# A change to a kernel

A Trainium2 kernel in Tile for eight cores. Each change is traced through the code before it is run; then its result is given, and at the end why.

## The inputs

From the reference program:

~~~python
kernel_name = 'mk_seq_postln_d1_jaxref_r8_28d2cb'
~~~

The reference program's inputs, by name, type and shape, before any split over the cores:

~~~text
L0_attn_x: bfloat16 [4, 1024, 128]
L0_attn_W_Q: bfloat16 [128, 128]
L0_attn_W_K: bfloat16 [128, 128]
L0_attn_W_V: bfloat16 [128, 128]
L0_attn_W_O: bfloat16 [128, 128]
L0_ffn_Wg: bfloat16 [128, 8]
L0_ffn_bg: bfloat16 [8]
L0_ffn_W1: bfloat16 [8, 128, 512]
L0_ffn_b1: bfloat16 [8, 512]
L0_ffn_W2: bfloat16 [8, 512, 128]
L0_ffn_b2: bfloat16 [8, 128]
~~~

## The kernel

This version passes the check below.

~~~python
import numpy as np
from contextlib import ExitStack
from concourse import bass, mybir
from concourse.masks import make_identity
BF = mybir.dt.bfloat16
F32 = mybir.dt.float32
A = mybir.AluOpType
F = mybir.ActivationFunctionType
AX = mybir.AxisListType
B, S, D, H, DK, E, HID = 4, 1024, 128, 16, 8, 8, 512
NQ = 512
SC = 1.0 / float(np.sqrt(8.0))
def input_shard_spec():
    return {"L0_attn_x": (("core_a", "core_b"), None, None)}
def _bf16(a):
    import ml_dtypes
    return np.ascontiguousarray(a.astype(np.float32)).astype(ml_dtypes.bfloat16)
def _tables():
    theta = 1.0 / 10000.0 ** (np.arange(0, DK, 2, dtype=np.float32) / DK)
    ang = np.arange(S, dtype=np.float32)[None, :] * theta.astype(np.float32)[:, None]
    cos, sin = np.cos(ang), np.sin(ang)
    cos8 = np.concatenate([cos, cos], 0)
    sin8 = np.concatenate([-sin, sin], 0)
    ktab = np.tile(np.concatenate([cos8, cos8, sin8, sin8], 0), (4, 1))
    qfull = np.tile(np.concatenate([cos8, sin8, cos8, sin8], 0), (4, 1))
    per = np.zeros((2, 128, NQ + 64), np.float32)
    rowid = np.zeros((2, 128, 4), np.float32)
    for p in range(2):
        q = np.arange(NQ)
        rows = 4 * (q // 2) + 2 * p + q % 2
        per[p, :, :256] = qfull[:, rows[:256]]
        per[p, :, 256:320] = rows[None, :64] >= np.arange(128)[:, None]
        per[p, :, 320:] = qfull[:, rows[256:]]
        rowid[p] = rows.reshape(4, 128).T
    return _bf16(ktab), _bf16(per), rowid
class K:
    pass
def kernel(tc, ins, outs):
    nc = tc.nc
    x = ins["L0_attn_x"]
    out = outs[0]
    ktab_np, per_np, rowid_np = _tables()
    ktab_d = nc.inline_tensor(ktab_np, name="ktab")
    per_d = nc.inline_tensor(per_np, name="pertab")
    rowid_d = nc.inline_tensor(rowid_np, name="rowidtab")
    st = ExitStack()
    with st:
        cp = st.enter_context(tc.sbuf_pool(name="const", bufs=1))
        wp = st.enter_context(tc.sbuf_pool(name="work", bufs=3))
        pa = st.enter_context(tc.psum_pool(name="pacc", bufs=2))
        att = ExitStack()
        pp = att.enter_context(tc.psum_pool(name="ps", bufs=3))
        cache = {}
        def acc_tile(shape, dt, name):
            return pa.tile(shape, dt, name=name, tag="acc")
        def ct(shape, dt, name):
            if name not in cache:
                cache[name] = cp.tile(shape, dt, name=name)
            return cache[name]
        ET = mybir.EngineType
        st.enter_context(tc.manual_schedule(engines={ET.PE, ET.DVE, ET.Activation}))
        par_pe = nc.tensor.partition_id() % 2
        wqk = cp.tile([128, 2, D], BF, name="wqk")
        xk = cp.tile([128, 8, D], BF, name="xk")
        xkv = x[0].rearrange("(t s) d -> s t d", s=128)
        nc.sync.dma_start(xk[:, 0:4, :], xkv[:, 0:4, :])
        nc.scalar.dma_start(wqk[:, 0, :], ins["L0_attn_W_Q"][:, :])
        nc.scalar.dma_start(wqk[:, 1, :], ins["L0_attn_W_K"][:, :])
        pid = nc.sync.partition_id()
        par = pid % 2
        ktab = cp.tile([128, S], BF, name="ktabs")
        per = cp.tile([128, NQ + 64], BF, name="per")
        nc.sync.dma_start(per[:, 0:320], per_d[bass.ds(par, 1), :, 0:320].rearrange("o a b -> (o a) b"))
        nc.scalar.dma_start(ktab[:, 0:512], ktab_d[:, 0:512])
        wv = cp.tile([128, D], BF, name="wv")
        nc.sync.dma_start(wv[:], ins["L0_attn_W_V"][:, :])
        nc.sync.dma_start(xk[:, 4:8, :], xkv[:, 4:8, :])
        nc.sync.dma_start(ktab[:, 512:1024], ktab_d[:, 512:1024])
        nc.sync.dma_start(per[:, 320:576], per_d[bass.ds(par, 1), :, 320:576].rearrange("o a b -> (o a) b"))
        wo = cp.tile([128, D], BF, name="wo")
        nc.sync.dma_start(wo[:], ins["L0_attn_W_O"][:, :])
        xq = cp.tile([128, 2, 2, D], BF, name="xq")
        xv = x[0].rearrange("(h k p m) d -> p k h (m d)", h=2, p=2, m=2)
        nc.sync.dma_start(xq[:].rearrange("k h m d -> k h (m d)"), xv[bass.ds(par, 1)].rearrange("o k h f -> (o k) h f"))
        rowid = cp.tile([128, 4], F32, name="rowid")
        nc.sync.dma_start(rowid[:], rowid_d[bass.ds(par, 1)].rearrange("o a b -> (o a) b"))
        wg = cp.tile([128, E], BF, name="wg")
        nc.sync.dma_start(wg[:], ins["L0_ffn_Wg"][:, :])
        wgr0 = cp.tile([128, E], BF, name="wgr0")
        nc.sync.dma_start(wgr0[:], ins["L0_ffn_Wg"][0:1, :].rearrange("a b -> (a b)").partition_broadcast(128))
        b2 = cp.tile([E, D], BF, name="b2")
        nc.sync.dma_start(b2[:], ins["L0_ffn_b2"][:, :])
        w1 = cp.tile([128, E, HID], BF, name="w1")
        nc.sync.dma_start(w1[:], ins["L0_ffn_W1"][:, :, :].rearrange("e f h -> f e h"))
        w1r0 = cp.tile([128, E, HID], BF, name="w1r0")
        nc.sync.dma_start(w1r0[:], ins["L0_ffn_W1"][:, 0, :].partition_broadcast(128))
        w2 = cp.tile([128, E, 4, D], BF, name="w2")
        nc.sync.dma_start(w2[:], ins["L0_ffn_W2"][:, :, :].rearrange("e (c h) f -> h e c f", h=128))
        ident = cp.tile([128, 128], BF, name="ident")
        make_identity(nc, ident[:])
        va = cp.tile([128, 8, H, 9], BF, name="va")
        nc.gpsimd.memset(va[:, :, :, 8], 1.0)
        odd_bufs = []
        for g in range(4):
            ob = cp.tile([128, 2, 4, 128], BF, name=f"odd{g}")
            nc.gpsimd.memset(ob[:, :, :, 0:64], 0.0)
            odd_bufs.append(ob)
        onec = cp.tile([128, 1], BF, name="onec")
        nc.gpsimd.memset(onec[:], 1.0)
        mhalf = cp.tile([128, 2], F32, name="mhalf")
        nc.gpsimd.memset(mhalf[:], -0.5)
        iot = cp.tile([128, 2, E], F32, name="iot")
        nc.gpsimd.iota(iot[:], pattern=[[0, 2], [1, E]], base=0, channel_multiplier=0, allow_small_or_imprecise_dtypes=True)
        mask = per[:, 256:320]
        x1h, x1l = [], []
        for part in range(2):
            th = cp.tile([128, 2, 128], BF, name=f"x1h{part}")
            nc.gpsimd.memset(th[:, :, 0:1], 1.0)
            tl = cp.tile([128, 2, 128], BF, name=f"x1l{part}")
            nc.gpsimd.memset(tl[:, :, 0:1], 0.0)
            x1h.append(th)
            x1l.append(tl)
        wgd = cp.tile([128, E], F32, name="wgd")
        wgh = cp.tile([128, E], BF, name="wgh")
        wgl = cp.tile([128, E], BF, name="wgl")
        nc.gpsimd.tensor_tensor(wgd[:], wg[:], wgr0[:], op=A.subtract)
        nc.gpsimd.tensor_copy(wgh[:], wgd[:])
        nc.gpsimd.tensor_tensor(wgl[:], wgd[:], wgh[:], op=A.subtract)
        nc.gpsimd.dma_start(wgh[0:1], ins["L0_ffn_bg"][:][None, :])
        pq = cp.tile([128, H, 2, 2, 8], BF, name="pq")
        pk = cp.tile([128, H, 2, 2, 8], BF, name="pk")
        idv = ident[:].rearrange("d (h e) -> d h e", e=8)
        wqp0 = cp.tile([128, 2, 128], BF, name="wqp0")
        wqpr = cp.tile([128, 2, 384], BF, name="wqpr")
        xT = cp.tile([128, S], BF, name="xT")
        wvT = cp.tile([128, 128], BF, name="wvT")
        woT = cp.tile([128, 128], BF, name="woT")
        q2 = cp.tile([128, 4, NQ], BF, name="q2")
        k2 = cp.tile([128, 4, S], BF, name="k2")
        xTq = xT[:].rearrange("d (k p m) -> d k p m", p=2, m=2)
        def build_perm(a, b):
            for r in range(2):
                nc.vector.tensor_copy(pq[:, a:b, r, 0, :], idv[:, a:b])
                nc.vector.tensor_copy(pq[:, a:b, r, 1, 0:4], idv[:, a:b, 4:8])
                nc.vector.tensor_copy(pq[:, a:b, r, 1, 4:8], idv[:, a:b, 0:4])
            for r in range(2):
                nc.vector.tensor_copy(pk[:, a:b, 0, r, :], idv[:, a:b])
                nc.vector.tensor_copy(pk[:, a:b, 1, r, 0:4], idv[:, a:b, 4:8])
                nc.vector.tensor_copy(pk[:, a:b, 1, r, 4:8], idv[:, a:b, 0:4])
        def pad_weights(ps, a, b, dst):
            for i, pm in enumerate((pq, pk)):
                nc.tensor.matmul(ps, lhsT=wqk[:, i, :], rhs=pm[:, a:b].rearrange("d h a b e -> d (h a b e)"), start=True, stop=True) if False else \
                    nc.tensor.matmul(ps[:, i, 0:32 * (b - a)], lhsT=wqk[:, i, :], rhs=pm[:, a:b].rearrange("d h a b e -> d (h a b e)"), start=True, stop=True)
            nc.scalar.copy(dst[:], ps[:, :, 0:32 * (b - a)])
        def xtrans(h):
            ps = acc_tile([128, 4, 128], BF, "xT_ps")
            for t in range(4):
                nc.tensor.transpose(ps[:, t, :], xk[:, 4 * h + t, :], ident[:])
            nc.vector.tensor_copy(xT[:, h * 512:(h + 1) * 512], ps[:].rearrange("d t s -> d (t s)"))
        def wtrans(dst, src, copy):
            ps = acc_tile([128, 128], BF, "wt_ps")
            nc.tensor.transpose(ps[:], src[:], ident[:])
            copy(dst[:], ps[:])
        def wpad(i, g):
            return wqp0[:, i, :] if g == 0 else wqpr[:, i, (g - 1) * 128:g * 128]
        def project(g, h):
            if g == 0 and h == 0:
                ps = pp.tile([128, 2, 512], F32, name="pj", tag="sc")
            def kk():
                pk_ = ps[:, 1, :] if g == 0 and h == 0 else acc_tile([128, 512], F32, "pjk")[:]
                nc.tensor.matmul(pk_, lhsT=wpad(1, g), rhs=xT[:, h * 512:(h + 1) * 512], start=True, stop=True)
                nc.vector.tensor_tensor(k2[:, g, h * 512:(h + 1) * 512], pk_, ktab[:, h * 512:(h + 1) * 512], op=A.mult)
            def qq():
                pq_ = ps[:, 0, 0:256] if g == 0 and h == 0 else acc_tile([128, 256], F32, "pjq")[:]
                nc.tensor.matmul(pq_.rearrange("p (k o m) -> p k o m", o=1, m=2), lhsT=wpad(0, g),
                                 rhs=xTq[:, 128 * h:128 * h + 128, bass.ds(par_pe, 1), :],
                                 start=True, stop=True)
                nc.vector.tensor_tensor(q2[:, g, h * 256:(h + 1) * 256], pq_, per[:, h * 320:h * 320 + 256], op=A.mult)
            if g == 0 and h == 0:
                qq()
                kk()
            else:
                kk()
                qq()
        def vproj(h, copy):
            ps = acc_tile([128, 4, 128], F32, "pv")
            for t in range(4):
                tt = 4 * h + t
                nc.tensor.matmul(ps[:, t, :], lhsT=xT[:, tt * 128:(tt + 1) * 128], rhs=wvT[:], start=True, stop=True)
            copy(va[:, 4 * h:4 * h + 4, :, 0:8], ps[:].rearrange("s t (h e) -> s t h e", e=8))
        o = cp.tile([128, 4, 128], BF, name="o")
        rz = cp.tile([128, 2, 2, H], F32, name="rz")
        class Acc:
            def __init__(self, part):
                self.t = None
                self.part = part
            def pv(self, lhsT, t, c, h):
                first = self.t is None
                if first:
                    self.t = acc_tile([128, 2, H, 9], F32, f"acc{self.part}")
                nc.tensor.matmul(self.t[:, c, h, :], lhsT=lhsT, rhs=va[:, t, h, :],
                                 start=first, stop=True, skip_group_check=True)
            def normalize(self):
                part = self.part
                nc.vector.reciprocal(rz[:, part], self.t[:, :, :, 8])
                nc.vector.tensor_tensor(o[:, 2 * part:2 * part + 2, :].rearrange("p c (j e) -> p c j e", e=8),
                                        self.t[:, :, :, 0:8],
                                        rz[:, part].unsqueeze(3).broadcast_to([128, 2, H, 8]), op=A.mult)
        def pair(acc, g, pieces, masked):
            base = 2 * acc.part
            sc = [pp.tile([128, 2, 512], F32, name="sc", tag="sc") for _ in range(2)]
            for (t, co, qo, n) in pieces:
                for j in range(4):
                    nc.tensor.matmul(sc[j // 2][:, j % 2, co:co + n],
                                     lhsT=k2[32 * j:32 * j + 32, g, t * 128:(t + 1) * 128],
                                     rhs=q2[32 * j:32 * j + 32, g, qo:qo + n],
                                     start=True, stop=True)
            res = []
            for jp in range(2):
                pt = wp.tile([128, 2, 512], BF, name="pt", bufs=6)
                nc.scalar.activation(pt[:], sc[jp][:], F.Exp, scale=SC)
                def msk(pt=pt):
                    v = pt[:].rearrange("p j (a b) -> p j a b", b=128)[:, :, 0:4:3, 0:64]
                    mv = mask.rearrange("p (a b c) -> p a b c", a=1, b=1).broadcast_to([128, 2, 2, 64])
                    nc.vector.tensor_tensor(v, v, mv, op=A.mult)
                def fin(pt=pt, jp=jp):
                    for (t, co, qo, n) in pieces:
                        for c in range(n // 128):
                            for jj in range(2):
                                acc.pv(pt[:, jj, co + c * 128:co + c * 128 + 128], t, qo // 128 + c - base, 4 * g + 2 * jp + jj)
                res.append((msk if masked else None, fin))
            return res
        def odd_pair(acc, gp):
            part = acc.part
            sc = [pp.tile([128, 2, 512], F32, name="sco", tag="sc") for _ in range(2)]
            for gg in range(2):
                for i in range(2):
                    t = 4 * part + 2 * i + 1
                    for j in range(4):
                        nc.tensor.matmul(sc[j // 2][:, j % 2, gg * 128 + 64 * i:gg * 128 + 64 * i + 64],
                                         lhsT=k2[32 * j:32 * j + 32, 2 * gp + gg, t * 128:(t + 1) * 128],
                                         rhs=q2[32 * j:32 * j + 32, 2 * gp + gg, 64 * t:64 * t + 64],
                                         start=True, stop=True)
            res = []
            for jp in range(2):
                pt = odd_bufs[2 * gp + jp]
                v = pt[:, :, :, 64:128]
                nc.scalar.activation(v, sc[jp][:, :, 0:256].rearrange("p j (i c) -> p j i c", i=4), F.Exp, scale=SC)
                def msk(v=v):
                    mv = mask.rearrange("p (a b c) -> p a b c", a=1, b=1).broadcast_to([128, 2, 4, 64])
                    nc.vector.tensor_tensor(v, v, mv, op=A.mult)
                def fin(pt=pt, jp=jp):
                    for gg in range(2):
                        for i in range(2):
                            for jj in range(2):
                                acc.pv(pt[:, jj, 2 * gg + i, :], 4 * part + 2 * i + 1, i, 4 * (2 * gp + gg) + 2 * jp + jj)
                res.append((msk, fin))
            return res
        UA = [(0, 0, 0, 256), (1, 256, 128, 128), (2, 384, 128, 128)]
        UB = [[(0, 0, 256, 256), (1, 256, 256, 256)],
              [(2, 0, 256, 256), (3, 256, 256, 256)],
              [(4, 0, 256, 256), (5, 256, 384, 128), (6, 384, 384, 128)]]
        masks, pvs_ = [], []
        def step(res):
            for m_, f_ in res:
                masks.append(m_)
                pvs_.append(f_)
        def drain(nm, npv):
            while len(masks) > nm:
                f = masks.pop(0)
                if f is not None:
                    f()
            while len(pvs_) > npv:
                pvs_.pop(0)()
        accA, accB = Acc(0), Acc(1)
        build_perm(0, 4)
        xtrans(0)
        pad_weights(acc_tile([128, 2, 128], F32, "wps0"), 0, 4, wqp0)
        build_perm(4, 16)
        project(0, 0)
        pad_weights(pp.tile([128, 2, 512], F32, name="wps", tag="sc"), 4, 16, wqpr)
        step(pair(accA, 0, UA, True))
        wtrans(wvT, wv, nc.vector.tensor_copy)
        project(1, 0)
        vproj(0, nc.vector.tensor_copy)
        drain(1, 3)
        step(pair(accA, 1, UA, True))
        project(2, 0)
        drain(1, 3)
        step(odd_pair(accA, 0))
        project(3, 0)
        drain(1, 3)
        step(pair(accA, 2, UA, True))
        xtrans(1)
        drain(1, 3)
        step(pair(accA, 3, UA, True))
        project(0, 1)
        drain(1, 3)
        step(odd_pair(accA, 1))
        vproj(1, nc.vector.tensor_copy)
        drain(1, 3)
        def prep_w1():
            nc.gpsimd.tensor_tensor(w1[:], w1[:], w1r0[:], op=A.subtract)
            nc.gpsimd.dma_start(w1[0:1], ins["L0_ffn_b1"][:, :][None, :, :])
        prep_w1()
        T = [K(), K()]
        def lnstats(src, nm):
            stt = ct([128, 2, 6], F32, f"st{nm}")
            mv = ct([128, 2, 2], F32, f"mv{nm}")
            rs = ct([128, 2], F32, f"rs{nm}")
            for m in range(2):
                nc.vector.bn_stats(stt[:, m, :], src[:, m, :])
            for m in range(2):
                nc.vector.bn_aggr(mv[:, m, :], stt[:, m, :])
            nc.vector.tensor_scalar(rs[:], mv[:, :, 1], 1e-5, None, op0=A.add)
            nc.gpsimd.tensor_tensor(rs[:], rs[:], mhalf[:], op=A.pow)
            return mv, rs
        def post(part):
            k = T[part]
            n = str(part)
            oT_ps = acc_tile([128, 2, 128], BF, "oT_ps")
            for c in range(2):
                nc.tensor.transpose(oT_ps[:, c, :], o[:, 2 * part + c, :], ident[:])
            oT = ct([128, 256], BF, "oT" + n)
            nc.vector.tensor_copy(oT[:], oT_ps[:].rearrange("p c q -> p (c q)"))
            yield
            oTv = oT[:].rearrange("e (k m) -> e m k", m=2)
            y_ps = acc_tile([128, 2, 128], F32, "y_ps")
            for m in range(2):
                nc.tensor.matmul(y_ps[:, m, :], lhsT=oTv[:, m, :], rhs=woT[:], start=True, stop=True)
            xr = ct([128, 2, 128], F32, "xr" + n)
            nc.vector.tensor_tensor(xr[:], y_ps[:], xq[:, part], op=A.add)
            mv, rs = lnstats(xr, "a" + n)
            yield
            xh, xl = x1h[part], x1l[part]
            for m in range(2):
                nc.vector.tensor_scalar(xh[:, m, 1:128], xr[:, m, 1:128], mv[:, m, 0:1], rs[:, m:m + 1], op0=A.subtract, op1=A.mult)
            yield
            xT_ps = acc_tile([128, 2, 2, 128], BF, "xlT_ps")
            for m in range(2):
                nc.tensor.transpose(xT_ps[:, 0, m, :], xh[:, m, :], ident[:])
            k.x1 = ct([128, 2, 128], F32, "x1" + n)
            for m in range(2):
                nc.vector.tensor_scalar(k.x1[:, m, :], xr[:, m, :], mv[:, m, 0:1], rs[:, m:m + 1], op0=A.subtract, op1=A.mult)
            nc.vector.tensor_tensor(xl[:, :, 1:128], k.x1[:, :, 1:128], xh[:, :, 1:128], op=A.subtract)
            yield
            for m in range(2):
                nc.tensor.transpose(xT_ps[:, 1, m, :], xl[:, m, :], ident[:])
            k.xf = ct([128, 2, 2, 128], BF, "xf" + n)
            nc.vector.tensor_copy(k.xf[:], xT_ps[:])
            yield
            lg_ps = acc_tile([128, 2, E], F32, "lg_ps")
            for m in range(2):
                nc.tensor.matmul(lg_ps[:, m, :], lhsT=k.xf[:, 0, m, :], rhs=wgh[:], start=True, stop=False)
                nc.tensor.matmul(lg_ps[:, m, :], lhsT=k.xf[:, 0, m, :], rhs=wgl[:], start=False, stop=False)
                nc.tensor.matmul(lg_ps[:, m, :], lhsT=k.xf[:, 1, m, :], rhs=wgh[:], start=False, stop=True)
            lg = ct([128, 2, E], F32, "lg" + n)
            nc.vector.tensor_copy(lg[:], lg_ps[:])
            mx = ct([128, 2, 8], F32, "mx" + n)
            ix = ct([128, 2, 8], mybir.dt.uint32, "ix" + n)
            for m in range(2):
                nc.vector.max(mx[:, m, :], lg[:, m, :])
            ex = ct([128, 2, E], F32, "exl" + n)
            th = ct([128, 2, E], F32, "th" + n)
            nc.vector.tensor_tensor(ex[:], lg[:], mx[:, :, 0:1].broadcast_to([128, 2, E]), op=A.subtract)
            nc.scalar.activation(th[:], ex[:], F.Tanh, scale=0.5)
            for m in range(2):
                nc.vector.max_index(ix[:, m, :], mx[:, m, :], lg[:, m, :])
            ixf = ct([128, 2, 2], F32, "ixf" + n)
            nc.vector.tensor_copy(ixf[:], ix[:, :, 0:2])
            yield
            m0 = ct([128, 2, E], F32, "m0" + n)
            m1 = ct([128, 2, E], F32, "m1" + n)
            nc.vector.tensor_tensor(m0[:], iot[:], ixf[:, :, 0:1].broadcast_to([128, 2, E]), op=A.is_equal)
            nc.vector.tensor_tensor(m1[:], iot[:], ixf[:, :, 1:2].broadcast_to([128, 2, E]), op=A.is_equal)
            nc.vector.tensor_tensor(m0[:], m0[:], m1[:], op=A.add)
            nc.vector.tensor_scalar(ex[:], th[:], -1.0, 1.0, op0=A.mult, op1=A.add)
            nc.vector.reciprocal(ex[:], ex[:])
            nc.vector.scalar_tensor_tensor(ex[:], th[:], 1.0, ex[:], op0=A.add, op1=A.mult)
            nc.vector.tensor_tensor(m0[:], m0[:], ex[:], op=A.mult)
            sm = ct([128, 2, 2], F32, "sm" + n)
            nc.vector.tensor_reduce(sm[:, 0, :], ex[:], op=A.add, axis=AX.X)
            nc.vector.tensor_reduce(sm[:, 1, :], m0[:], op=A.add, axis=AX.X)
            den = ct([128, 2], F32, "den" + n)
            nc.vector.scalar_tensor_tensor(den[:], sm[:, 0, :], 1e-8, sm[:, 1, :], op0=A.mult, op1=A.add)
            nc.vector.reciprocal(den[:], den[:])
            k.sel = ct([128, 2, E], F32, "sel" + n)
            nc.vector.tensor_tensor(k.sel[:], m0[:], den[:].unsqueeze(2).broadcast_to([128, 2, E]), op=A.mult)
            selb = ct([128, 2, E], BF, "selb" + n)
            nc.vector.tensor_copy(selb[:], k.sel[:])
            yield
            sT_ps = acc_tile([E, 2, 128], BF, "sT_ps")
            for m in range(2):
                nc.tensor.transpose(sT_ps[:, m, :], selb[:, m, :], ident[:])
            sT = ct([E, 2, 128], BF, "sT" + n)
            nc.vector.tensor_copy(sT[:], sT_ps[:])
            yield
            bb_ps = acc_tile([128, 2, 128], F32, "bb_ps")
            for m in range(2):
                nc.tensor.matmul(bb_ps[:, m, :], lhsT=sT[:, m, :], rhs=b2[:], start=True, stop=True)
            k.ac = ct([128, 2, 128], F32, "ac" + n)
            nc.vector.tensor_tensor(k.ac[:], bb_ps[:], k.x1[:], op=A.add)
        def run(gen, n=99):
            for _ in range(n):
                if next(gen, StopIteration) is StopIteration:
                    break
        post0 = post(0)
        np_ = 0
        for g in range(4):
            for ui, u in enumerate(UB):
                if np_ >= 5:
                    run(post0, 1)
                step(pair(accB, g, u, ui == 2))
                np_ += 1
                if np_ <= 3:
                    project(np_, 1)
                drain(1, 3)
                if np_ == 2:
                    accA.normalize()
                if np_ == 4:
                    wtrans(woT, wo, nc.vector.tensor_copy)
            if g % 2 == 1:
                step(odd_pair(accB, g // 2))
                drain(1, 3)
        run(post0)
        att.close()
        ph = st.enter_context(tc.psum_pool(name="phid", bufs=2, reuse_waits="tile"))
        every = cp.tile([128, 2, 8, 256], BF, name="every")
        ov = out[:, :, :].rearrange("b (h k p m) d -> h k b (p m d)", h=2, p=2, m=2)
        def wsl(w, e, c):
            if isinstance(e, int):
                return w[:, e, c, :] if w is w2 else w[:, e, c]
            v = w[:, bass.ds(e, 1)]
            return v[:, 0, c, :] if w is w2 else v[:, 0, c]
        def w1_mm(part, e, ps=None):
            xf2 = T[part].xf[:, 0].rearrange("f m k -> f (m k)")
            if ps is None:
                ps = ph.tile([128, 4, 256], F32, name="hps", tag="hps")
            for c in range(4):
                nc.tensor.matmul(ps[:, c, :], lhsT=wsl(w1, e, slice(c * 128, (c + 1) * 128)), rhs=xf2, start=True, stop=True)
            return ps
        def gelu(ps, hT=None):
            if hT is None:
                hT = wp.tile([128, 4, 256], BF, name="hT", bufs=4)
            nc.scalar.activation(hT[:], ps[:], F.Gelu_apprx_tanh)
            return hT
        def w2_mm(part, e, hT):
            k = T[part]
            yo = ph.tile([128, 2, 128], F32, name="yo", tag="yo")
            for m in range(2):
                for c in range(4):
                    nc.tensor.matmul(yo[:, m, :], lhsT=hT[:, c, m * 128:(m + 1) * 128], rhs=wsl(w2, e, c), start=(c == 0), stop=(c == 3))
            for m in range(2):
                nc.vector.scalar_tensor_tensor(k.ac[:, m, :], yo[:, m, :], (k.sel[:, m, e:e + 1] if isinstance(e, int) else k.sel[:, m, bass.ds(e, 1)]), k.ac[:, m, :], op0=A.mult, op1=A.add)
        def finish(part):
            fin = cp.tile([128, 2, 128], BF, name=f"fin{part}")
            src = T[part].ac
            mv, rs = lnstats(src, f"b{part}")
            for m in range(2):
                nc.vector.tensor_scalar(fin[:, m, :], src[:, m, :], mv[:, m, 0:1], rs[:, m:m + 1], op0=A.subtract, op1=A.mult)
            with tc.collective(replica_groups=[list(range(8))], shared_outs=[every[:, part]], sems=1) as cc:
                (recv,) = cc.sems
                cc.remote_dma_broadcast_einops(every[:, part], fin[:].rearrange("p m d -> p (m d)"), remote_sem=recv, repeat="R p f -> S p R f")
                cc.wait_inc(recv, 16, acquire=[every[:, part]])
            nc.sync.dma_start(ov[part], every[:, part].rearrange("k (b p) f -> k b (p f)", p=2))
        def slow_attention():
            kid = ct([128, S], F32, "kid")
            nc.gpsimd.iota(kid[:], pattern=[[1, S]], base=0, channel_multiplier=0, allow_small_or_imprecise_dtypes=True)
            k2x = ct([32, H, S], BF, "k2x")
            q2x = ct([32, H, NQ], BF, "q2x")
            k2v = k2x[:].rearrange("r (g j) s -> r g j s", j=4)
            q2v = q2x[:].rearrange("r (g j) s -> r g j s", j=4)
            for j in range(4):
                nc.sync.dma_start(k2v[:, :, j, :], k2[32 * j:32 * j + 32, :, :])
                nc.sync.dma_start(q2v[:, :, j, :], q2[32 * j:32 * j + 32, :, :])
            mb = ct([128, S], F32, "mb")
            ssb = ct([128, S], F32, "ssb")
            pb = ct([128, S], BF, "pb")
            ptb = ct([128, 8, 128], BF, "ptb")
            vh = ct([128, 8, 9], BF, "vh")
            nm = ct([128, 1], F32, "nm")
            rr = ct([128, 1], F32, "rr")
            with tc.For_i(0, H, 1) as h:
                nc.vector.tensor_copy(vh[:], va[:, :, bass.ds(h, 1), :].rearrange("p t o e -> p t (o e)"))
                with tc.For_i(0, 4, 1) as c:
                    nc.vector.tensor_scalar(mb[:], kid[:], rowid[:, bass.ds(c, 1)], -3.0e38, op0=A.is_gt, op1=A.mult)
                    for k0 in range(0, S, 512):
                        sps = acc_tile([128, 512], F32, "s_ps")
                        nc.tensor.matmul(sps[:], lhsT=q2x[:, bass.ds(h, 1), bass.ds(c * 128, 128)].rearrange("r o q -> r (o q)"),
                                         rhs=k2x[:, bass.ds(h, 1), k0:k0 + 512].rearrange("r o q -> r (o q)"), start=True, stop=True)
                        nc.vector.tensor_tensor(ssb[:, k0:k0 + 512], sps[:], mb[:, k0:k0 + 512], op=A.add)
                    nc.vector.tensor_reduce(nm[:], ssb[:], op=A.max, axis=AX.X)
                    nc.vector.tensor_scalar(nm[:], nm[:], -SC, None, op0=A.mult)
                    nc.scalar.activation(pb[:], ssb[:], F.Exp, bias=nm[:], scale=SC)
                    tps = acc_tile([128, 8, 128], BF, "t_ps")
                    for t in range(8):
                        nc.tensor.transpose(tps[:, t, :], pb[:, t * 128:(t + 1) * 128], ident[:])
                    nc.vector.tensor_copy(ptb[:], tps[:])
                    pvs = acc_tile([128, 9], F32, "pv_ps")
                    for t in range(8):
                        nc.tensor.matmul(pvs[:], lhsT=ptb[:, t, :], rhs=vh[:, t, :], start=(t == 0), stop=(t == 7))
                    nc.vector.reciprocal(rr[:], pvs[:, 8:9])
                    nc.vector.tensor_scalar(o[:, bass.ds(c, 1), bass.ds(8 * h, 8)].rearrange("p o e -> p (o e)"), pvs[:, 0:8], rr[:], None, op0=A.mult)
        flag = cp.tile([1, 1], mybir.dt.int32, name="flag")
        def check_flag():
            rzf = rz[:].rearrange("p a c h -> p (a c h)")
            ok1 = cp.tile([128, 64], BF, name="ok1")
            ok2 = cp.tile([128, 64], BF, name="ok2")
            nc.vector.tensor_scalar(ok1[:], rzf, 1e-30, None, op0=A.is_ge)
            nc.vector.scalar_tensor_tensor(ok2[:], rzf, 1e20, ok1[:], op0=A.is_le, op1=A.mult)
            yield
            cps = acc_tile([1, 64], F32, "cnt_ps")
            nc.tensor.matmul(cps[:], lhsT=onec[:], rhs=ok2[:], start=True, stop=True)
            cf = cp.tile([1, 1], F32, name="cntf")
            nc.vector.tensor_reduce(cf[:], cps[:], op=A.add, axis=AX.X)
            nc.vector.tensor_copy(flag[:], cf[:])
        hp, hT = {}, {}
        def expert_step(part, e, n=E):
            k = (part, e)
            hT[k] = gelu(hp[k])
            nxt = (part, e + 1) if e + 1 < E else (part + 1, 0)
            if nxt[0] < 2:
                hp[nxt] = w1_mm(*nxt)
            prv = (part, e - 1) if e > 0 else (part - 1, E - 1)
            if prv[0] >= 0:
                w2_mm(prv[0], prv[1], hT[prv])
        hp[0, 0] = w1_mm(0, 0)
        drain(0, 0)
        accB.normalize()
        hT[0, 0] = gelu(hp[0, 0])
        hp[0, 1] = w1_mm(0, 1)
        chk = check_flag()
        run(chk, 1)
        post1 = post(1)
        run(post1, 1)
        for e in range(1, E):
            expert_step(0, e)
            run(chk, 1)
            run(post1, 1)
        run(post1)
        count = nc.values_load(flag[:], engines=[ET.PE, ET.DVE, ET.Activation, ET.Pool, ET.SP], min_val=0, max_val=8192)
        expert_step(1, 0)
        with tc.If(count < 8192):
            slow_attention()
            run(post(0))
            run(post(1))
            scratch = ph.tile([128, 4, 256], F32, name="hps", tag="hps")
            hx = wp.tile([128, 4, 256], BF, name="hT", bufs=4)
            with tc.For_i(0, E, 1) as e:
                w1_mm(0, e, scratch)
                gelu(scratch, hx)
                w2_mm(0, e, hx)
            w1_mm(1, 0, scratch)
            gelu(scratch, hT[1, 0])
            w1_mm(1, 1, hp[1, 1])
        finish(0)
        for e in range(1, E):
            expert_step(1, e)
        w2_mm(1, E - 1, hT[1, E - 1])
        finish(1)
~~~

## The check

Each version is built for the chip and then run in the instruction-level simulator with its race detector on. The run must end, and the outputs must be finite and agree with the reference within bounds. A version can fail by a data race, a semaphore race, a deadlock, NaN or inf, wrong values, a read of memory that it has not written, or a refusal by the build. The simulator fills memory that was never written with NaN and refuses most reads of bytes that still belong to an earlier tile. Tile gives a tile its slot at its first write; tiles of one tag take their slots in the order in which the code first writes them, while other ready work may be reordered; a deadlock over slots is found when the kernel is built. The race detector takes semaphore waits and drains, with what follows from them, as order. Queue order serves between TensorE's matmuls and transposes, except in the row-tile case below; on another engine it does not order a compute instruction's write after an earlier compute instruction's read, whatever the distance. It also counts as data races, when nothing orders them, two engines on one PSUM bank and 32-partition quadrant, reads included; two matmuls from different row tiles of one tiling mode into one bank and quadrant; and two Pool instructions in which different Q7 cores both read or both write the same 16 partitions, the cores being counted from each operand's start partition. A wait on an engine's compute instruction covers its earlier compute instructions. Most reads of SBUF or PSUM bytes last written under another tensor's name are refused, padding included.

## Change 1, to the kernel above

~~~diff
--- before.py
+++ after.py
@@ -59,6 +59,10 @@
             return cache[name]
         ET = mybir.EngineType
         st.enter_context(tc.manual_schedule(engines={ET.PE, ET.DVE, ET.Activation}))
+        zt = cp.tile([128, 2], BF, name="zt")
+        nc.vector.memset(zt[:], 0.0)
+        zp = acc_tile([2, 2], F32, "zp")
+        nc.tensor.matmul(zp[:], lhsT=zt[:], rhs=zt[:], start=True, stop=True)
         par_pe = nc.tensor.partition_id() % 2
         wqk = cp.tile([128, 2, D], BF, name="wqk")
         xk = cp.tile([128, 8, D], BF, name="xk")
@@ -98,6 +102,19 @@
         nc.sync.dma_start(w2[:], ins["L0_ffn_W2"][:, :, :].rearrange("e (c h) f -> h e c f", h=128))
         ident = cp.tile([128, 128], BF, name="ident")
         make_identity(nc, ident[:])
+        pq = cp.tile([128, H, 2, 2, 8], BF, name="pq")
+        pk = cp.tile([128, H, 2, 2, 8], BF, name="pk")
+        idv = ident[:].rearrange("d (h e) -> d h e", e=8)
+        def build_perm(eng, a, b):
+            for r in range(2):
+                eng.tensor_copy(pq[:, a:b, r, 0, :], idv[:, a:b])
+                eng.tensor_copy(pq[:, a:b, r, 1, 0:4], idv[:, a:b, 4:8])
+                eng.tensor_copy(pq[:, a:b, r, 1, 4:8], idv[:, a:b, 0:4])
+            for r in range(2):
+                eng.tensor_copy(pk[:, a:b, 0, r, :], idv[:, a:b])
+                eng.tensor_copy(pk[:, a:b, 1, r, 0:4], idv[:, a:b, 4:8])
+                eng.tensor_copy(pk[:, a:b, 1, r, 4:8], idv[:, a:b, 0:4])
+        build_perm(nc.gpsimd, 4, 16)
         va = cp.tile([128, 8, H, 9], BF, name="va")
         nc.gpsimd.memset(va[:, :, :, 8], 1.0)
         odd_bufs = []
@@ -127,9 +144,6 @@
         nc.gpsimd.tensor_copy(wgh[:], wgd[:])
         nc.gpsimd.tensor_tensor(wgl[:], wgd[:], wgh[:], op=A.subtract)
         nc.gpsimd.dma_start(wgh[0:1], ins["L0_ffn_bg"][:][None, :])
-        pq = cp.tile([128, H, 2, 2, 8], BF, name="pq")
-        pk = cp.tile([128, H, 2, 2, 8], BF, name="pk")
-        idv = ident[:].rearrange("d (h e) -> d h e", e=8)
         wqp0 = cp.tile([128, 2, 128], BF, name="wqp0")
         wqpr = cp.tile([128, 2, 384], BF, name="wqpr")
         xT = cp.tile([128, S], BF, name="xT")
@@ -138,15 +152,6 @@
         q2 = cp.tile([128, 4, NQ], BF, name="q2")
         k2 = cp.tile([128, 4, S], BF, name="k2")
         xTq = xT[:].rearrange("d (k p m) -> d k p m", p=2, m=2)
-        def build_perm(a, b):
-            for r in range(2):
-                nc.vector.tensor_copy(pq[:, a:b, r, 0, :], idv[:, a:b])
-                nc.vector.tensor_copy(pq[:, a:b, r, 1, 0:4], idv[:, a:b, 4:8])
-                nc.vector.tensor_copy(pq[:, a:b, r, 1, 4:8], idv[:, a:b, 0:4])
-            for r in range(2):
-                nc.vector.tensor_copy(pk[:, a:b, 0, r, :], idv[:, a:b])
-                nc.vector.tensor_copy(pk[:, a:b, 1, r, 0:4], idv[:, a:b, 4:8])
-                nc.vector.tensor_copy(pk[:, a:b, 1, r, 4:8], idv[:, a:b, 0:4])
         def pad_weights(ps, a, b, dst):
             for i, pm in enumerate((pq, pk)):
                 nc.tensor.matmul(ps, lhsT=wqk[:, i, :], rhs=pm[:, a:b].rearrange("d h a b e -> d (h a b e)"), start=True, stop=True) if False else \
@@ -163,25 +168,24 @@
             copy(dst[:], ps[:])
         def wpad(i, g):
             return wqp0[:, i, :] if g == 0 else wqpr[:, i, (g - 1) * 128:g * 128]
-        def project(g, h):
-            if g == 0 and h == 0:
-                ps = pp.tile([128, 2, 512], F32, name="pj", tag="sc")
-            def kk():
-                pk_ = ps[:, 1, :] if g == 0 and h == 0 else acc_tile([128, 512], F32, "pjk")[:]
-                nc.tensor.matmul(pk_, lhsT=wpad(1, g), rhs=xT[:, h * 512:(h + 1) * 512], start=True, stop=True)
-                nc.vector.tensor_tensor(k2[:, g, h * 512:(h + 1) * 512], pk_, ktab[:, h * 512:(h + 1) * 512], op=A.mult)
-            def qq():
-                pq_ = ps[:, 0, 0:256] if g == 0 and h == 0 else acc_tile([128, 256], F32, "pjq")[:]
-                nc.tensor.matmul(pq_.rearrange("p (k o m) -> p k o m", o=1, m=2), lhsT=wpad(0, g),
-                                 rhs=xTq[:, 128 * h:128 * h + 128, bass.ds(par_pe, 1), :],
-                                 start=True, stop=True)
-                nc.vector.tensor_tensor(q2[:, g, h * 256:(h + 1) * 256], pq_, per[:, h * 320:h * 320 + 256], op=A.mult)
-            if g == 0 and h == 0:
-                qq()
-                kk()
-            else:
-                kk()
-                qq()
+        def project_big(g, h):
+            ps = pp.tile([128, 2, 512], F32, name="pj", tag="sc")
+            nc.tensor.matmul(ps[:, 0, 0:256].rearrange("p (k o m) -> p k o m", o=1, m=2), lhsT=wpad(0, g),
+                             rhs=xTq[:, 128 * h:128 * h + 128, bass.ds(par_pe, 1), :],
+                             start=True, stop=True)
+            nc.tensor.matmul(ps[:, 1, :], lhsT=wpad(1, g), rhs=xT[:, h * 512:(h + 1) * 512], start=True, stop=True)
+            nc.vector.tensor_tensor(q2[:, g, h * 256:(h + 1) * 256], ps[:, 0, 0:256], per[:, h * 320:h * 320 + 256], op=A.mult)
+            nc.vector.tensor_tensor(k2[:, g, h * 512:(h + 1) * 512], ps[:, 1, :], ktab[:, h * 512:(h + 1) * 512], op=A.mult)
+        def project_k(g, h):
+            pk_ = acc_tile([128, 512], F32, "pjk")
+            nc.tensor.matmul(pk_[:], lhsT=wpad(1, g), rhs=xT[:, h * 512:(h + 1) * 512], start=True, stop=True)
+            nc.vector.tensor_tensor(k2[:, g, h * 512:(h + 1) * 512], pk_[:], ktab[:, h * 512:(h + 1) * 512], op=A.mult)
+        def project_q(g, h):
+            pq_ = acc_tile([128, 256], F32, "pjq")
+            nc.tensor.matmul(pq_[:].rearrange("p (k o m) -> p k o m", o=1, m=2), lhsT=wpad(0, g),
+                             rhs=xTq[:, 128 * h:128 * h + 128, bass.ds(par_pe, 1), :],
+                             start=True, stop=True)
+            nc.vector.tensor_tensor(q2[:, g, h * 256:(h + 1) * 256], pq_[:], per[:, h * 320:h * 320 + 256], op=A.mult)
         def vproj(h, copy):
             ps = acc_tile([128, 4, 128], F32, "pv")
             for t in range(4):
@@ -206,11 +210,14 @@
                 nc.vector.tensor_tensor(o[:, 2 * part:2 * part + 2, :].rearrange("p c (j e) -> p c j e", e=8),
                                         self.t[:, :, :, 0:8],
                                         rz[:, part].unsqueeze(3).broadcast_to([128, 2, H, 8]), op=A.mult)
-        def pair(acc, g, pieces, masked):
+        def pair(acc, g, pieces, masked, seq=False):
             base = 2 * acc.part
             sc = [pp.tile([128, 2, 512], F32, name="sc", tag="sc") for _ in range(2)]
-            for (t, co, qo, n) in pieces:
-                for j in range(4):
+            order = [(p, j) for p in pieces for j in range(4)]
+            if seq:
+                order = [(p, 2 * jp + jj) for jp in range(2) for p in pieces for jj in range(2)]
+            for (t, co, qo, n), j in order:
+                if True:
                     nc.tensor.matmul(sc[j // 2][:, j % 2, co:co + n],
                                      lhsT=k2[32 * j:32 * j + 32, g, t * 128:(t + 1) * 128],
                                      rhs=q2[32 * j:32 * j + 32, g, qo:qo + n],
@@ -273,32 +280,34 @@
             while len(pvs_) > npv:
                 pvs_.pop(0)()
         accA, accB = Acc(0), Acc(1)
-        build_perm(0, 4)
+        build_perm(nc.vector, 0, 4)
         xtrans(0)
         pad_weights(acc_tile([128, 2, 128], F32, "wps0"), 0, 4, wqp0)
-        build_perm(4, 16)
-        project(0, 0)
+        project_big(0, 0)
         pad_weights(pp.tile([128, 2, 512], F32, name="wps", tag="sc"), 4, 16, wqpr)
         step(pair(accA, 0, UA, True))
         wtrans(wvT, wv, nc.vector.tensor_copy)
-        project(1, 0)
+        project_big(1, 0)
         vproj(0, nc.vector.tensor_copy)
+        drain(1, 99)
+        step(pair(accA, 1, UA, True, seq=True))
+        project_k(2, 0)
         drain(1, 3)
-        step(pair(accA, 1, UA, True))
-        project(2, 0)
+        project_q(2, 0)
+        step(odd_pair(accA, 0))
         drain(1, 3)
-        step(odd_pair(accA, 0))
-        project(3, 0)
+        project_k(3, 0)
+        step(pair(accA, 2, UA, True))
         drain(1, 3)
-        step(pair(accA, 2, UA, True))
+        project_q(3, 0)
         xtrans(1)
+        step(pair(accA, 3, UA, True))
+        project_k(0, 1)
         drain(1, 3)
-        step(pair(accA, 3, UA, True))
-        project(0, 1)
+        project_q(0, 1)
+        step(odd_pair(accA, 1))
         drain(1, 3)
-        step(odd_pair(accA, 1))
         vproj(1, nc.vector.tensor_copy)
-        drain(1, 3)
         def prep_w1():
             nc.gpsimd.tensor_tensor(w1[:], w1[:], w1r0[:], op=A.subtract)
             nc.gpsimd.dma_start(w1[0:1], ins["L0_ffn_b1"][:, :][None, :, :])
@@ -332,22 +341,25 @@
             nc.vector.tensor_tensor(xr[:], y_ps[:], xq[:, part], op=A.add)
             mv, rs = lnstats(xr, "a" + n)
             yield
+            yield
             xh, xl = x1h[part], x1l[part]
             for m in range(2):
                 nc.vector.tensor_scalar(xh[:, m, 1:128], xr[:, m, 1:128], mv[:, m, 0:1], rs[:, m:m + 1], op0=A.subtract, op1=A.mult)
             yield
-            xT_ps = acc_tile([128, 2, 2, 128], BF, "xlT_ps")
+            xT_ps = acc_tile([128, 1, 2, 128], BF, "xlT_ps")
+            k.xf = ct([128, 2, 2, 128], BF, "xf" + n)
             for m in range(2):
                 nc.tensor.transpose(xT_ps[:, 0, m, :], xh[:, m, :], ident[:])
+            nc.vector.tensor_copy(k.xf[:, 0], xT_ps[:, 0])
             k.x1 = ct([128, 2, 128], F32, "x1" + n)
             for m in range(2):
                 nc.vector.tensor_scalar(k.x1[:, m, :], xr[:, m, :], mv[:, m, 0:1], rs[:, m:m + 1], op0=A.subtract, op1=A.mult)
             nc.vector.tensor_tensor(xl[:, :, 1:128], k.x1[:, :, 1:128], xh[:, :, 1:128], op=A.subtract)
             yield
-            for m in range(2):
-                nc.tensor.transpose(xT_ps[:, 1, m, :], xl[:, m, :], ident[:])
-            k.xf = ct([128, 2, 2, 128], BF, "xf" + n)
-            nc.vector.tensor_copy(k.xf[:], xT_ps[:])
+            xL_ps = acc_tile([128, 2, 128], BF, "xL_ps")
+            for m in range(2):
+                nc.tensor.transpose(xL_ps[:, m, :], xl[:, m, :], ident[:])
+            nc.vector.tensor_copy(k.xf[:, 1], xL_ps[:])
             yield
             lg_ps = acc_tile([128, 2, E], F32, "lg_ps")
             for m in range(2):
@@ -368,12 +380,12 @@
                 nc.vector.max_index(ix[:, m, :], mx[:, m, :], lg[:, m, :])
             ixf = ct([128, 2, 2], F32, "ixf" + n)
             nc.vector.tensor_copy(ixf[:], ix[:, :, 0:2])
-            yield
             m0 = ct([128, 2, E], F32, "m0" + n)
             m1 = ct([128, 2, E], F32, "m1" + n)
             nc.vector.tensor_tensor(m0[:], iot[:], ixf[:, :, 0:1].broadcast_to([128, 2, E]), op=A.is_equal)
             nc.vector.tensor_tensor(m1[:], iot[:], ixf[:, :, 1:2].broadcast_to([128, 2, E]), op=A.is_equal)
             nc.vector.tensor_tensor(m0[:], m0[:], m1[:], op=A.add)
+            yield
             nc.vector.tensor_scalar(ex[:], th[:], -1.0, 1.0, op0=A.mult, op1=A.add)
             nc.vector.reciprocal(ex[:], ex[:])
             nc.vector.scalar_tensor_tensor(ex[:], th[:], 1.0, ex[:], op0=A.add, op1=A.mult)
@@ -405,23 +417,21 @@
                 if next(gen, StopIteration) is StopIteration:
                     break
         post0 = post(0)
-        np_ = 0
-        for g in range(4):
-            for ui, u in enumerate(UB):
-                if np_ >= 5:
-                    run(post0, 1)
-                step(pair(accB, g, u, ui == 2))
-                np_ += 1
-                if np_ <= 3:
-                    project(np_, 1)
-                drain(1, 3)
-                if np_ == 2:
-                    accA.normalize()
-                if np_ == 4:
-                    wtrans(woT, wo, nc.vector.tensor_copy)
-            if g % 2 == 1:
-                step(odd_pair(accB, g // 2))
-                drain(1, 3)
+        seq_b = [(0, 0), (0, 1), (0, 2), (1, 0), (1, 1), (1, 2), ("odd", 0), (2, 0), (2, 1), (2, 2), (3, 2), ("odd", 1), (3, 0), (3, 1)]
+        for i, (g, ui) in enumerate(seq_b):
+            last = i == len(seq_b) - 1
+            step(odd_pair(accB, ui) if g == "odd" else pair(accB, g, UB[ui], ui == 2))
+            if i < 3:
+                project_k(i + 1, 1)
+            drain(1, 2 if i == 0 else 3)
+            if i == 0:
+                accA.normalize()
+            if i < 3:
+                project_q(i + 1, 1)
+            if i == 3:
+                wtrans(woT, wo, nc.vector.tensor_copy)
+            if i >= 4:
+                run(post0, 1)
         run(post0)
         att.close()
         ph = st.enter_context(tc.psum_pool(name="phid", bufs=2, reuse_waits="tile"))
@@ -441,7 +451,7 @@
             return ps
         def gelu(ps, hT=None):
             if hT is None:
-                hT = wp.tile([128, 4, 256], BF, name="hT", bufs=4)
+                hT = wp.tile([128, 4, 256], BF, name="hT", bufs=5)
             nc.scalar.activation(hT[:], ps[:], F.Gelu_apprx_tanh)
             return hT
         def w2_mm(part, e, hT):
@@ -530,31 +540,37 @@
         hT[0, 0] = gelu(hp[0, 0])
         hp[0, 1] = w1_mm(0, 1)
         chk = check_flag()
-        run(chk, 1)
         post1 = post(1)
         run(post1, 1)
+        run(chk, 1)
         for e in range(1, E):
             expert_step(0, e)
+            run(post1, 1)
             run(chk, 1)
-            run(post1, 1)
+            if e == 4:
+                count = nc.values_load(flag[:], engines=[ET.PE, ET.DVE, ET.Activation, ET.Pool, ET.SP], min_val=0, max_val=8192)
+        expert_step(1, 0)
+        run(post1, 1)
+        hT[1, 1] = gelu(hp[1, 1])
+        hp[1, 2] = w1_mm(1, 2)
         run(post1)
-        count = nc.values_load(flag[:], engines=[ET.PE, ET.DVE, ET.Activation, ET.Pool, ET.SP], min_val=0, max_val=8192)
-        expert_step(1, 0)
         with tc.If(count < 8192):
             slow_attention()
             run(post(0))
             run(post(1))
             scratch = ph.tile([128, 4, 256], F32, name="hps", tag="hps")
-            hx = wp.tile([128, 4, 256], BF, name="hT", bufs=4)
+            hx = wp.tile([128, 4, 256], BF, name="hT", bufs=5)
             with tc.For_i(0, E, 1) as e:
                 w1_mm(0, e, scratch)
                 gelu(scratch, hx)
                 w2_mm(0, e, hx)
-            w1_mm(1, 0, scratch)
-            gelu(scratch, hT[1, 0])
-            w1_mm(1, 1, hp[1, 1])
+            for e in range(2):
+                w1_mm(1, e, scratch)
+                gelu(scratch, hT[1, e])
+            w1_mm(1, 2, hp[1, 2])
+        w2_mm(1, 0, hT[1, 0])
         finish(0)
-        for e in range(1, E):
+        for e in range(2, E):
             expert_step(1, e)
         w2_mm(1, E - 1, hT[1, E - 1])
         finish(1)
~~~

### Trace

1. The diff, in order.
 - New `zt` (SBUF, 4 bytes per partition), a DVE memset, and `zp`, a [2,2] F32 tile under tag "acc", with one matmul.
 - `build_perm` takes an engine. Its (4,16) call moves to Pool, straight after `make_identity`; `pq`, `pk` and `idv` move up with it.
 - `project` splits into `project_big` (tag "sc", two banks), `project_k` and `project_q` (tag "acc").
 - `pair` gets `seq`, which reorders its score matmuls.
 - The phase for `accA` is re-sequenced.
 - `post` gets an extra yield, splits `xlT_ps` into `xT_ps` and `xL_ps`, and moves one yield.
 - `seq_b` replaces the double loop for `accB`.
 - `hT` goes from 4 to 5 bufs.
 - `values_load` moves to e == 4. Expert (1,1)'s gelu and `w1_mm(1, 2)` move before the If, and `w2_mm(1, 0, ...)` moves after it.

2. Is the `zp` matmul legal, and does it leave anything harmful? `zt` is memset over all 128 partitions before PE reads it, and K=128, M=2, N=2 fits one bank. Nothing reads `zp`. The next "acc" tile, `xT_ps`, is four transposes covering all 512 columns that the DVE copy reads. A later "acc" tile in `zp`'s bank is written first by PE, also from row 0, so TensorE queue order suffices. Any `has_written` bits left by `zp` matter only to a matmul without `start`; `accA` opens with `start=first`, which the Trainium skill's PSUM page says clears the whole bank over the written quadrants. Closed.

3. Is Pool allowed these copies, and who orders them? `pq`, `pk` and `ident` are SBUF, so the ban on PSUM for GpSimd does not apply. Every operand starts at partition 0, so each Q7 core stays on its own 16 partitions. DVE writes heads 0:4 and Pool heads 4:16, which are different bytes. `pad_weights(..., 4, 16, wqpr)` reads Pool's part and `pad_weights(..., 0, 4, wqp0)` DVE's; Tile derives both waits from those accesses. `ident` is written by `make_identity` before either call. `build_perm` is defined after `idv`, so no name is missing.

4. "sc" slots (3 bufs of two banks). First writes: pj(0,0) s0, wps s1, pair0's sc s2 and s0, pj(1,0) s1, then pair1's two sc. The second sc of pair0 waits for DVE's `q2`/`k2` multiplies, which come earlier in DVE's order. pj(1,0) waits for the ScalarE copy of wps, which precedes the exps. Does pj(1,0) need `wqpr`? Yes, from that same earlier copy. Pair1's tiles wait for readers of earlier tiles, pair0's exps or DVE's multiplies of pj(1,0), all already issued. No wait points forward. wps reads columns 0:384 of both banks, and both were written.

5. Could `seq` put two row tiles into one bank? Row tile 32*j writes `sc[j // 2][:, j % 2, ...]`, and [512] F32 is one 2 KiB bank, so each j owns a bank in either order. For `UA`, the new order is jp 0: pieces × j=0,1; then jp 1: j=2,3. The columns 0:256, 256:384 and 384:512 are filled in every bank before the exp. Closed by `order`, which only permutes the same twelve matmuls.

6. Queue of fins for `accA`. After pair0 there are 2; `drain(1, 99)` pops no fin and one mask. Pair1 makes 4, and the drain leaves 3, so one fin opens `accA`, after `vproj(0)`. odd0, pair2, pair3 and odd1 each go 5 → 3. Left: pair3's jp 1 and odd1's two. At most 5 `pt` are alive against `bufs=6`. Masks stay one behind while at least two fins stay, so no fin precedes its mask.

 Operands: odd0 needs groups 0 and 1, projected by the two `project_big` calls. Pair2 needs `project_k(2, 0)` and `project_q(2, 0)`, both earlier. Pair3 follows `project_q(3, 0)`. `project_k(0, 1)` follows `xtrans(1)`. odd1 follows all of groups 2 and 3.

7. Can `accA` and `accB` hold both "acc" slots while a third tile waits? i=0: 3+2=5 fins. `project_k(1, 1)` uses the slot beside `accA`; `drain(1, 2)` pops exactly the three `accA` fins, then `accA.normalize()`, then `project_q(1, 1)`. i=1: 2+2=4, `project_k(2, 1)`, and the drain to 3 pops one fin, which opens `accB`. `accA` is already read out, so one slot is left for `project_q(2, 1)`. The suspicion fails on the constant 2 at i == 0.

 Middle trip i=6: odd_pair(accB, 0) rewrites `odd_bufs` 0 and 1, whose earlier fins were drained. Last trip i=13: (3,1), unmasked, with 3 fins left for `drain(0, 0)`. All of UB[0..2] for four groups and both odds appear once. `project_q(3, 1)` at i=2 precedes (3,2) at i=10.

8. `post0` runs at i=4..13: ten calls. Its segments are oT; y/xr; empty; xh; xT and x1; xL; logits; selection; sT; bb: ten. `woT` is ready at i=3, and its use is at i=5. Each segment now has one PSUM tile, read before the segment ends, so the single free slot beside `accB` suffices. `xT_ps` of shape [128,1,2,128] is read as `xT_ps[:, 0]`, fully written; both halves of `k.xf` are written before the logits. `ex` is overwritten only after `th`, so Tile orders DVE's rewrite after Tanh's read.

9. Expert pipeline. `post1` runs once, then once after each of steps 1..7. `w1_mm(1, 0)` is issued inside expert_step(0, 7), when seven segments have run, so `T[1].xf[:, 0]` exists (segment 5). Segment 9 follows `expert_step(1, 0)`, and the rest follows `w1_mm(1, 2)`. `k.sel` and `k.ac` for part 1 are ready before `w2_mm(1, 0, hT[1, 0])`.

 `chk`: its first part runs after `accB.normalize()`, so both halves of `rz` are written; the flag is written at e=1 and loaded at e=4. The load waits only on earlier DVE work.

10. The If. Is an hps slot free for `scratch`? hp[1,0] and hp[1,1] are read by gelus before the If; only hp[1,2] lives across it, so one of two slots is free. hT[1,0] and hT[1,1] live across it, and `hx` takes another of five. The branch resets `ac` of both parts, redoes part 0's experts, refreshes hT[1,0], hT[1,1] and hp[1,2], and leaves `w2_mm(1, 0)` to the common path. A contribution counted twice or lost was the question; the line after the If counts it once on both paths. The loop from 2 then consumes hp[1,2] and hT[1,1].

11. Space: one more hT is 2 KiB and `zt` is tiny. PSUM stays 2+6 banks, later 2+4+2.

12. No fault found. The riskiest new access is the opening of `accB` under tag "acc" while `accA` may still hold a slot; `drain(1, 2 if i == 0 else 3)` followed by `accA.normalize()` closes it. Next comes `scratch` beside hp[1,2], closed by the early gelu of hp[1,1]. The forecast is a pass, with leftover risk in slot handling around the If.

Verdict before the run: it passes the check (chance of passing: 88 in 100).

### Result

The version passed the check.

## Why change 1 passed

A near version deadlocked:

~~~text
concourse.bass_interp.DeadlockException: Deadlock detected!
Tile pjq_531 (needed by I-532, InstMatmult from kernel.py::185) is waiting for a slot of tag 'acc' of pool 'pacc' (bufs=2); all of that tag's slots are held by acc0_294, acc1_522.
If the tiles on a line above must be live at the same time, raise bufs= for their tag or give some of them another tag.
Core 0, ins I-533, InstTensorTensor from kernel.py::188 deadlocked waiting for instruction I-532, InstMatmult from kernel.py::185 to complete in instruction I-533
Core 0, ins I-536, InstMatmult from kernel.py::221 deadlocked waiting for instruction I-532, InstMatmult from kernel.py::185 to start in instruction I-536
[cut]
~~~

From that version to this one:

~~~diff
--- before.py
+++ after.py
@@ -424,10 +424,9 @@
             if i < 3:
                 project_k(i + 1, 1)
-            drain(1, 1 if i == 0 else 3)
+            drain(1, 2 if i == 0 else 3)
+            if i == 0:
+                accA.normalize()
             if i < 3:
                 project_q(i + 1, 1)
-            if i == 1:
-                drain(1, 2)
-                accA.normalize()
             if i == 3:
                 wtrans(woT, wo, nc.vector.tensor_copy)
~~~

`acc` has two slots, and the `accA` to `accB` handover is where this version could most easily break. Three `accA` fins are left when trip i=0 of `seq_b` adds two for `accB`, making five. `drain(1, 2 if i == 0 else 3)` pops exactly the three, and `accA.normalize()` then reads `accA` before `project_q(1, 1)` asks for a slot. `accB` first opens at i=1, when four fins are drained to three.

The near version's `drain(1, 1 if i == 0 else 3)` popped four. The fourth opened `accB` while `accA.normalize()` still stood under `if i == 1`, after that trip's `project_q`. The message shows this: `pjq_531` waits for a slot, and `acc0_294` and `acc1_522` hold both. The PE and DVE orders are fixed by `manual_schedule`. I-533, likely that tile's `q2` multiply on DVE, waits for I-532 and stands before the normalize that would free `acc0_294`, so the wait is circular.

In the earlier passing kernel, the drain at `np_ == 2` pops the last `accA` fin and the first `accB` fin, and `accA.normalize()` follows with no `acc` tile between.

The rule comes from the code and the message: an accumulator keeps its slot until its last reader, and where `manual_schedule` fixes the engines' orders, that reader must not stand behind work on a tile that needs the slot.

On a chip. No chip run of this version is shown, and a pass in the simulator leaves that open.

The trace in hindsight. The forecast was right. Step 7 decided it: 3+2=5, three popped, normalize, then `project_q(1, 1)`. The near version's message confirms that suspicion as real.

Step 8 has one false statement: "Each segment now has one PSUM tile". Of the ten segments, seven have one (`oT_ps`, `y_ps`, `xT_ps`, `xL_ps`, `lg_ps`, `sT_ps`, `bb_ps`) and three have none (the empty one, `xh`, the selection). At most one per segment still supports its conclusion. Step 1 also says that `w2_mm(1, 0, ...)` moves after the If, but it already stood there, inside `expert_step(1, 1)` after `finish(0)`; the change only moves it ahead of `finish(0)`, and step 10's count does not depend on this.

The pass settles the doubt about slots in the build, including `scratch` beside `hp[1, 2]`. Whether the simulated inputs took the `tc.If` arm is not shown, so its values count as not run. No step rested on left-out lines.

To carry over. When work is re-sequenced around two long-lived accumulators that share a two-slot tag, count the queued closures popped at the handover and check that the old accumulator's last reader comes before the next tile that needs a slot once the new one is open.
